# A change to a kernel

A Trainium2 kernel in Tile. Each change is traced through the code before it is run; then its result is given, and at the end why.

## The inputs

From the reference program:

~~~python
kernel_name = 'mk_xattn_seq_d4_seqx_r4_88f8f2'
~~~

The reference program's inputs, by name, type and shape:

~~~text
x: float32 [32, 128, 1024]
ctx_4096: float32 [32, 128, 1024]
mask_Bx1x4096_ff1: float32 [32, 1, 1024]
L0_xattn_W_in: float32 [384, 128]
L0_xattn_b_in: float32 [384]
L0_xattn_W_out: float32 [128, 128]
L0_xattn_b_out: float32 [128]
L1_xattn_Wq: float32 [1024, 1024]
L1_xattn_Aq: float32 [1024, 16]
L1_xattn_Bq: float32 [16, 1024]
L1_xattn_Wk: float32 [1024, 256]
L1_xattn_Ak: float32 [1024, 16]
L1_xattn_Bk: float32 [16, 256]
L1_xattn_Wv: float32 [1024, 256]
L1_xattn_Av: float32 [1024, 16]
L1_xattn_Bv: float32 [16, 256]
L1_xattn_Wo: float32 [1024, 1024]
L1_xattn_Ao: float32 [1024, 16]
L1_xattn_Bo: float32 [16, 1024]
L2_xattn_W_in: float32 [384, 128]
L2_xattn_b_in: float32 [384]
L2_xattn_W_out: float32 [128, 128]
L2_xattn_b_out: float32 [128]
L3_xattn_W1: float32 [6, 6]
L3_xattn_g1: float32 [6]
L3_xattn_b1: float32 [6]
L3_xattn_W2: float32 [3, 6]
L3_xattn_g2: float32 [3]
L3_xattn_b2: float32 [3]
L3_xattn_W3: float32 [1, 3]
L3_xattn_g3: float32 [1]
L3_xattn_b3: float32 [1]
~~~

## The kernel

This version passes the check below.

~~~python
import math
from contextlib import ExitStack
import concourse.bass as bass
import concourse.tile as tile
from concourse import mybir
from concourse.masks import make_identity
from concourse._compat import with_exitstack
F32 = mybir.dt.float32
U32 = mybir.dt.uint32
BF16 = mybir.dt.bfloat16
AF = mybir.ActivationFunctionType
ALU = mybir.AluOpType
AX = mybir.AxisListType
PSUM = bass.MemoryType.PSUM
DRAM = bass.MemoryType.DRAM
P = 128
B, C, T = 32, 128, 1024
NT = T // P
NH0, CH = 8, 64
DH0 = C // NH0
NCH = T // CH
NEG = -1000000000.0
EPS = 1e-05
NH1, NKV, HD = 32, 8, 32
KV = NKV * HD
R = 16
LORA = 2.0
KN = 30
KR = 32
TINY = 1e-20
LOWEST = -3.4028234663852886e38
CT = 2 * NT
NCK = B * NT // CT
CW = CT * KN
HALF_PI = math.pi / 2.0
def bcast(ap, axis, n):
    v = ap.unsqueeze(axis)
    shape = list(v.shape)
    shape[axis] = n
    return v.to_broadcast(shape)
@with_exitstack
def stacked_xattn_kernel(ctx: ExitStack, tc: tile.TileContext, io: dict, out: bass.AP):
    nc = tc.nc
    V, S, PE = nc.vector, nc.scalar, nc.tensor
    const = ctx.enter_context(tc.tile_pool(name="const", bufs=1))
    dram1 = ctx.enter_context(tc.tile_pool(name="dram1", bufs=1, space=DRAM))
    ident = const.tile([P, P], F32, name="ident")
    make_identity(nc, ident)
    mean_ones = const.tile([P, P], F32, name="mean_ones")
    V.memset(mean_ones, 1.0 / P)
    eps_t = const.tile([P, 1], F32, name="eps_t")
    V.memset(eps_t, EPS)
    NG = P // 4
    hl_d = dram1.tile([P, B, 2, NT * NG], BF16, name="hl_d")
    hi_d = dram1.tile([B * NT, KR, P], BF16, name="hi_d")
    quad = const.tile([P, 1], F32, name="quad")
    for q in range(4):
        V.memset(quad[32 * q : 32 * q + 32, :], 8.0 * q)
    att_d = dram1.tile([P, B * NT * KR], F32, name="att_d")
    x3_d = dram1.tile([P, B * NT * C], F32, name="x3_d")
    with ExitStack() as st:
        l3 = st.enter_context(tc.tile_pool(name="l3", bufs=1))
        kw = st.enter_context(tc.tile_pool(name="kw", bufs=2))
        kv_ = st.enter_context(tc.tile_pool(name="kv", bufs=3))
        w1p = st.enter_context(tc.tile_pool(name="w1p", bufs=1))
        pd_ps = st.enter_context(tc.tile_pool(name="pd_ps", bufs=2, space=PSUM))
        sm_ps = st.enter_context(tc.tile_pool(name="sm_ps", bufs=1, space=PSUM))
        g_ps = st.enter_context(tc.tile_pool(name="g_ps", bufs=1, space=PSUM))
        neg_one = l3.tile([P, 1], F32, name="neg_one")
        V.memset(neg_one, -1.0)
        neg_half = l3.tile([P, P], F32, name="neg_half")
        V.memset(neg_half, -0.5)
        co = l3.tile([P, B * NT * KN, 3], F32, name="co")
        cent = l3.tile([P, B * NT, 3], F32, name="cent")
        nc.sync.dma_start(cent, io["pts"].rearrange("(t p) i -> p t i", p=P))
        def small(name, n):
            t = l3.tile([P, n], F32, name=name)
            nc.sync.dma_start(t, io[name].partition_broadcast(P))
            return t
        W1, g1, b1 = small("W1", 36), small("g1", 6), small("b1", 6)
        W2, g2, b2 = small("W2", 18), small("g2", 3), small("b2", 3)
        W3, g3, b3 = small("W3", 3), small("g3", 1), small("b3", 1)
        u1 = l3.tile([P, 6, 3], F32, name="u1")
        ub = l3.tile([P, 6], F32, name="ub")
        W1v = W1.rearrange("p (j i) -> p j i", i=6)
        V.tensor_reduce(ub, W1v[:, :, 3:6], AX.X, ALU.add)
        V.tensor_scalar(ub, ub, 1.0 / 3.0, None, ALU.mult)
        V.tensor_tensor(u1, W1v[:, :, 0:3], W1v[:, :, 3:6], ALU.add)
        V.tensor_tensor(u1, u1, bcast(ub, 2, 3), ALU.subtract)
        ctab = l3.tile([P, 3, B, 3, NT], BF16, name="ctab")
        rest = l3.tile([P, B, 3, NT], F32, name="rest")
        V.tensor_copy(rest, cent.rearrange("p (b l) i -> p b i l", l=NT))
        for i in range(3):
            V.tensor_copy(ctab[:, i], rest)
            if i < 2:
                V.tensor_tensor(rest, rest, ctab[:, i], ALU.subtract)
        iota_p = l3.tile([P, 1], F32, name="iota_p")
        nc.gpsimd.iota(iota_p, pattern=[[0, 1]], base=0, channel_multiplier=1,
                       allow_small_or_imprecise_dtypes=True)
        iota_l = l3.tile([P, NT], F32, name="iota_l")
        nc.gpsimd.iota(iota_l, pattern=[[1, NT]], base=0, channel_multiplier=0,
                       allow_small_or_imprecise_dtypes=True)
        st1 = l3.tile([P, 6, NCK, 6], F32, name="st1")
        st2 = l3.tile([P, 3, NCK, 6], F32, name="st2")
        st3 = l3.tile([P, 1, NCK, 6], F32, name="st3")
        def work(tag):
            return w1p.tile([P, CW], F32, name=tag, tag=tag, bufs=2 if tag in "hqtw" else 1)
        def knn(b):
            p = kw.tile([P, T], F32, name="p")
            nc.sync.dma_start(p, io["ctx"][b])
            sq = kw.tile([P, T], F32, name="sq")
            S.activation(sq, p, AF.Square)
            xx_ps = sm_ps.tile([P, NT], F32, name="xx_ps")
            for t in range(NT):
                PE.matmul(xx_ps[:, t : t + 1], sq[:, t * P : t * P + P], neg_one, start=True, stop=True)
            idx = kw.tile([P, NT, KR], U32, name="idx")
            nxx = kw.tile([P, NT], F32, name="nxx")
            S.copy(nxx, xx_ps)
            for t in range(NT):
                pd = pd_ps.tile([P, T], F32, name="pd")
                for h in range(2):
                    s = slice(512 * h, 512 * h + 512)
                    PE.matmul(pd[:, s], p[:, t * P : t * P + P], p[:, s], start=True, stop=False)
                    PE.matmul(pd[:, s], neg_half, sq[:, s], start=False, stop=True)
                v = kv_.tile([P, T], F32, name="v")
                S.activation(v, pd, AF.Identity, bias=nxx[:, t : t + 1], scale=2.0)
                top = kv_.tile([P, 8], F32, name="top")
                for r in range(KR // 8):
                    ix = idx[:, t, 8 * r : 8 * r + 8]
                    V.max(top, v)
                    V.max_index(ix, top, v)
                    if r < KR // 8 - 1:
                        V.match_replace(v, top, v, LOWEST)
            n = slice(b * NT, (b + 1) * NT)
            ixt = kw.tile([P, NT, NG], U32, name="ixt")
            V.transpose(ixt.rearrange("p t g -> p (t g)"), idx.rearrange("p t k -> p (t k)"))
            u = kw.tile([P, NT, NG], U32, name="u")
            V.tensor_scalar(u, ixt, P - 1, None, ALU.bitwise_and)
            hl = kw.tile([P, 2, NT, NG], BF16, name="hl")
            V.tensor_copy(hl[:, 0], u)
            for q in range(4):
                h = slice(q * NG, q * NG + NG)
                nc.sync.dma_start(hi_d[n, :, h].rearrange("t k g -> k t g"), hl[h, 0])
            V.tensor_scalar(u, ixt, 7, None, ALU.logical_shift_right)
            V.tensor_scalar(hl[:, 1], u, quad, None, ALU.add)
            nc.sync.dma_start(hl_d[:, b], hl.rearrange("p e t g -> p e (t g)"))
            V.tensor_scalar(idx, idx, 7, None, ALU.logical_shift_right)
            lof = kw.tile([P, NT * KR], BF16, name="lof")
            V.tensor_copy(lof, idx.rearrange("p t k -> p (t k)"))
            el = kw.tile([P, NT * KR, NT], BF16, name="el", bufs=1)
            V.tensor_tensor(el, bcast(iota_l, 1, NT * KR), bcast(lof, 2, NT), ALU.is_equal)
            for t in range(NT):
                oh = kv_.tile([P, KN, P], BF16, name="oh", bufs=2)
                nc.sync.dma_start(
                    oh.rearrange("p k n -> p (k n)"),
                    hi_d[b * NT + t, 0:KN, :].rearrange("k n -> (k n)").partition_broadcast(P),
                )
                V.tensor_scalar(oh, oh, iota_p, None, ALU.is_equal)
                gps = g_ps.tile([P, 2, 512], F32, name="gps")
                for k in range(KN):
                    c0 = k % (KN // 2) * 3 * NT
                    for i in range(3):
                        PE.matmul(
                            gps[:, k // (KN // 2), c0 : c0 + 3 * NT],
                            oh[:, k, :],
                            ctab[:, i, b].rearrange("p i l -> p (i l)"),
                            start=(i == 0),
                            stop=(i == 2),
                        )
                sel = kv_.tile([P, KN, 3, NT], F32, name="sel", bufs=2)
                for h in range(2):
                    ks = slice(h * (KN // 2), (h + 1) * (KN // 2))
                    V.tensor_tensor(
                        sel[:, ks],
                        gps[:, h, 0 : 12 * KN].rearrange("p (k i l) -> p k i l", i=3, l=NT),
                        bcast(el[:, t * KR + ks.start : t * KR + ks.stop, :], 2, 3),
                        ALU.mult,
                    )
                V.tensor_reduce(co[:, (b * NT + t) * KN : (b * NT + t + 1) * KN, :], sel, AX.X, ALU.add)
        def atan2(dst, y, x, signed_x):
            ay, q, t = work("ay"), work("q"), work("t")
            S.activation(ay, y, AF.Abs)
            if signed_x:
                ax = work("ax")
                S.activation(ax, x, AF.Abs)
            else:
                ax = x
            V.tensor_tensor(q, ax, ay, ALU.max)
            V.reciprocal(q, q)
            V.tensor_tensor(t, ax, ay, ALU.min)
            V.tensor_tensor(q, q, t, ALU.mult)
            S.activation(q, q, AF.Arctan)
            V.tensor_tensor(t, ay, ax, ALU.is_gt)
            V.tensor_scalar(t, t, -2.0, None, ALU.mult)
            V.scalar_tensor_tensor(q, t, 1.0, q, ALU.add, ALU.mult)
            V.scalar_tensor_tensor(q, t, -HALF_PI / 2.0, q, ALU.mult, ALU.add)
            if signed_x:
                V.tensor_scalar(t, x, 0.0, -2.0, ALU.is_lt, ALU.mult)
                V.scalar_tensor_tensor(q, t, 1.0, q, ALU.add, ALU.mult)
                V.scalar_tensor_tensor(q, t, -HALF_PI, q, ALU.mult, ALU.add)
            V.tensor_scalar(t, y, 0.0, -2.0, ALU.is_lt, ALU.mult)
            V.scalar_tensor_tensor(dst, t, 1.0, q, ALU.add, ALU.mult)
        def sph(c):
            cols = slice(c * CW, c * CW + CW)
            cc = co[:, cols, :]
            rel = []
            for i in range(3):
                d = work(f"r{i}")
                V.tensor_tensor(
                    d.rearrange("p (t k) -> p t k", k=KN),
                    cc[:, :, i].rearrange("p (t k) -> p t k", k=KN),
                    bcast(cent[:, c * CT : c * CT + CT, i], 2, KN),
                    ALU.subtract,
                )
                rel.append(d)
            xr, yr, zr = rel
            s2, r2, w = work("s2"), work("rr"), work("w")
            S.activation(s2, xr, AF.Square)
            S.activation(w, yr, AF.Square)
            V.tensor_tensor(s2, s2, w, ALU.add)
            S.activation(w, zr, AF.Square)
            V.tensor_tensor(r2, s2, w, ALU.add)
            sxy = work("sxy")
            V.tensor_scalar(sxy, s2, TINY, None, ALU.max)
            S.activation(sxy, sxy, AF.Sqrt)
            V.tensor_scalar(w, r2, TINY, None, ALU.max)
            S.activation(cc[:, :, 0], w, AF.Sqrt)
            for y, x, q2 in ((zr, sxy, r2), (yr, xr, s2)):
                V.scalar_tensor_tensor(y, q2, TINY, y, ALU.is_ge, ALU.mult)
                V.scalar_tensor_tensor(x, q2, TINY, x, ALU.is_ge, ALU.mult)
                V.scalar_tensor_tensor(x, q2, TINY, x, ALU.is_lt, ALU.add)
            atan2(cc[:, :, 1], zr, sxy, False)
            atan2(cc[:, :, 2], yr, xr, True)
            for j in range(6):
                h = work("h")
                S.activation(h, cc[:, :, 0], AF.Copy, scale=u1[:, j, 0:1])
                for i in (1, 2):
                    V.scalar_tensor_tensor(h, cc[:, :, i], u1[:, j, i : i + 1], h, ALU.mult, ALU.add)
                V.bn_stats(st1[:, j, c, :], h)
        def bn_coefs(name, stats, n, g, bb):
            mv = l3.tile([P, n, 2], F32, name=f"mv_{name}")
            for j in range(n):
                V.bn_aggr(mv[:, j, :], stats[:, j, :, :].rearrange("p c s -> p (c s)"))
            mps = sm_ps.tile([P, 2 * n], F32, name=f"mps_{name}", tag="mps")
            mu = l3.tile([P, n], F32, name=f"mu_{name}")
            d = l3.tile([P, n], F32, name=f"d_{name}")
            a = l3.tile([P, n], F32, name=f"a_{name}")
            cst = l3.tile([P, n], F32, name=f"c_{name}")
            V.tensor_copy(d, mv[:, :, 0])
            PE.matmul(mps[:, 0:n], mean_ones, d, start=True, stop=True)
            V.tensor_copy(mu, mps[:, 0:n])
            V.tensor_tensor(d, d, mu, ALU.subtract)
            V.tensor_tensor(d, d, d, ALU.mult)
            V.tensor_tensor(d, d, mv[:, :, 1], ALU.add)
            PE.matmul(mps[:, n : 2 * n], mean_ones, d, start=True, stop=True)
            S.activation(a, mps[:, n : 2 * n], AF.Sqrt, bias=eps_t)
            V.reciprocal(a, a)
            V.tensor_tensor(a, a, g, ALU.mult)
            V.tensor_tensor(cst, mu, a, ALU.mult)
            V.tensor_tensor(cst, bb, cst, ALU.subtract)
            return a, cst
        def lrelu(dst, z):
            V.scalar_tensor_tensor(dst, z, 0.2, z, ALU.mult, ALU.max)
        for c in range(NCK):
            for b in (2 * c, 2 * c + 1):
                knn(b)
            if c:
                sph(c - 1)
        sph(NCK - 1)
        a1, c1 = bn_coefs("1", st1, 6, g1, b1)
        ua = l3.tile([P, 6, 3], F32, name="ua")
        V.tensor_tensor(ua, u1, bcast(a1, 2, 3), ALU.mult)
        for c in range(NCK):
            cc = co[:, c * CW : c * CW + CW, :]
            acc = [work(f"r{i}") for i in range(3)]
            for j in range(6):
                z = work("h")
                S.activation(z, cc[:, :, 0], AF.Identity, scale=ua[:, j, 0:1], bias=c1[:, j : j + 1])
                for i in (1, 2):
                    V.scalar_tensor_tensor(z, cc[:, :, i], ua[:, j, i : i + 1], z, ALU.mult, ALU.add)
                y = work("q")
                lrelu(y, z)
                for i in range(3):
                    wij = W2[:, 6 * i + j : 6 * i + j + 1]
                    if j == 0:
                        S.activation(acc[i], y, AF.Copy, scale=wij)
                    else:
                        dst = cc[:, :, i] if j == 5 else acc[i]
                        V.scalar_tensor_tensor(dst, y, wij, acc[i], ALU.mult, ALU.add)
            for i in range(3):
                V.bn_stats(st2[:, i, c, :], cc[:, :, i])
        a2, c2 = bn_coefs("2", st2, 3, g2, b2)
        for c in range(NCK):
            cc = co[:, c * CW : c * CW + CW, :]
            acc = work("r0")
            for i in range(3):
                z = work("h")
                S.activation(z, cc[:, :, i], AF.Identity, scale=a2[:, i : i + 1], bias=c2[:, i : i + 1])
                y = work("q")
                lrelu(y, z)
                if i == 0:
                    S.activation(acc, y, AF.Copy, scale=W3[:, 0:1])
                else:
                    dst = cc[:, :, 0] if i == 2 else acc
                    V.scalar_tensor_tensor(dst, y, W3[:, i : i + 1], acc, ALU.mult, ALU.add)
            V.bn_stats(st3[:, 0, c, :], cc[:, :, 0])
        a3, c3 = bn_coefs("3", st3, 1, g3, b3)
        for c in range(NCK):
            cc = co[:, c * CW : c * CW + CW, :]
            z, y = work("h"), work("q")
            S.activation(z, cc[:, :, 0], AF.Identity, scale=a3, bias=c3)
            lrelu(y, z)
            yv = y.rearrange("p (t k) -> p t k", k=KN)
            mx = kw.tile([P, CT], F32, name="mx3")
            V.tensor_reduce(mx, yv, AX.X, ALU.max)
            V.tensor_tensor(yv, yv, bcast(mx, 2, KN), ALU.subtract)
            S.activation(y, y, AF.Exp)
            sm = kw.tile([P, CT], F32, name="sm3")
            V.tensor_reduce(sm, yv, AX.X, ALU.add)
            V.reciprocal(sm, sm)
            yp = kw.tile([P, CT, KR], F32, name="yp")
            V.memset(yp[:, :, KN:KR], 0.0)
            V.tensor_tensor(yp[:, :, 0:KN], yv, bcast(sm, 2, KN), ALU.mult)
            nc.sync.dma_start(att_d[:, c * CT * KR : (c + 1) * CT * KR], yp.rearrange("p t k -> p (t k)"))
    lay = ExitStack()
    wts = lay.enter_context(tc.tile_pool(name="wts", bufs=1))
    ins = lay.enter_context(tc.tile_pool(name="ins", bufs=2))
    act = lay.enter_context(tc.tile_pool(name="act", bufs=5))
    wk = lay.enter_context(tc.tile_pool(name="wk", bufs=2))
    tn = lay.enter_context(tc.tile_pool(name="tn", bufs=4))
    mm_ps = lay.enter_context(tc.tile_pool(name="mm_ps", bufs=2, space=PSUM))
    sc_ps = lay.enter_context(tc.tile_pool(name="sc_ps", bufs=2, space=PSUM))
    tr_ps = lay.enter_context(tc.tile_pool(name="tr_ps", bufs=2, space=PSUM))
    o_ps = lay.enter_context(tc.tile_pool(name="o_ps", bufs=2, space=PSUM))
    hmask = wts.tile([P, NH0], F32, name="hmask")
    V.tensor_reduce(hmask, ident.rearrange("p (h d) -> p h d", d=DH0), AX.X, ALU.add)
    vmask = wts.tile([P, C], F32, name="vmask")
    vm = wts.tile([P, 2], F32, name="vm")
    V.tensor_reduce(vm, ident.rearrange("p (h k) -> p h k", k=CH), AX.X, ALU.add)
    V.tensor_copy(
        vmask.rearrange("p (g h d) -> p g h d", h=2, d=DH0),
        bcast(bcast(vm, 1, NH0 // 2), 3, DH0),
    )
    lw = {}
    for L in (0, 2):
        wi = wts.tile([P, 3 * C], F32, name=f"wi{L}")
        nc.sync.dma_start(wi, io[f"WiT{L}"])
        wo = wts.tile([P, C], F32, name=f"wo{L}")
        nc.sync.dma_start(wo, io[f"WoT{L}"])
        bi = wts.tile([P, 3], F32, name=f"bi{L}")
        nc.sync.dma_start(bi, io[f"bi{L}"])
        bo = wts.tile([P, 1], F32, name=f"bo{L}")
        nc.sync.dma_start(bo, io[f"bo{L}"])
        lw[L] = (wi, wo, bi, bo)
    NKB = T // P
    wq = wts.tile([P, NKB, T], F32, name="wq")
    nc.sync.dma_start(wq, io["Wq"].rearrange("(k p) n -> p k n", p=P))
    wkk = wts.tile([P, NKB, KV], F32, name="wkk")
    nc.sync.dma_start(wkk, io["Wk"].rearrange("(k p) n -> p k n", p=P))
    wv = wts.tile([P, NKB, KV], F32, name="wv")
    nc.sync.dma_start(wv, io["Wv"].rearrange("(k p) n -> p k n", p=P))
    wo1 = wts.tile([P, NKB, T], F32, name="wo1")
    nc.sync.dma_start(wo1, io["Wo"].rearrange("(k p) n -> p k n", p=P))
    for nm, w, n in (("q", wq, T), ("k", wkk, KV), ("v", wv, KV), ("o", wo1, T)):
        at = act.tile([R, T], F32, name=f"at_{nm}", tag="a4")
        nc.sync.dma_start(at, io[f"A{nm}T"])
        bt = act.tile([R, n], F32, name=f"bt_{nm}", tag="a4")
        nc.sync.dma_start(bt, io[f"B{nm}"])
        step = min(n, 512)
        for kb in range(NKB):
            lhs = at[:, kb * P : kb * P + P]
            for n0 in range(0, n, step):
                ps = mm_ps.tile([P, step], F32, name="lora_ps", tag="mm")
                PE.matmul(ps, lhs, bt[:, n0 : n0 + step], start=True, stop=True)
                V.scalar_tensor_tensor(
                    w[:, kb, n0 : n0 + step], ps, LORA, w[:, kb, n0 : n0 + step], ALU.mult, ALU.add
                )
    def softmax_rows(s, nh, scale):
        n = s.shape[2]
        S.activation(s, s, AF.Exp, scale=scale)
        sm = tn.tile([P, nh], F32, name="sm", tag=f"sm{nh}")
        V.tensor_reduce(sm, s, AX.X, ALU.add)
        V.reciprocal(sm, sm)
        V.tensor_tensor(s, s, bcast(sm, 2, n), ALU.mult)
    def transposed(s4):
        ps = tr_ps.tile([P, 4, P], F32, name="tr", tag="tr")
        for j in range(4):
            PE.transpose(ps[:, j, :], s4[:, j * P : j * P + P], ident)
        return ps
    def chunk_attention(L, cx, mrow, mbias, xin):
        wi, wo, bi, bo = lw[L]
        q = act.tile([P, T], F32, name="q", tag="a4")
        k = act.tile([P, T], F32, name="k", tag="a4")
        for n, dst in ((0, q), (1, k)):
            for h in range(2):
                ps = mm_ps.tile([P, 512], F32, name="qk_ps", tag="mm")
                PE.matmul(ps, wi[:, n * C : n * C + C], cx[:, 512 * h : 512 * h + 512], start=True, stop=True)
                S.activation(dst[:, 512 * h : 512 * h + 512], ps, AF.Identity, bias=bi[:, n : n + 1])
        vb = wk.tile([P, NCH, C], F32, name="vb", bufs=1)
        for g in range(NCH // 4):
            ps = mm_ps.tile([P, 4, C], F32, name="v_ps", tag="mm")
            for j in range(4):
                c0 = (4 * g + j) * CH
                for d in range(2):
                    PE.matmul(
                        ps[d * CH : d * CH + CH, j, :], cx[:, c0 : c0 + CH], wi[:, 2 * C : 3 * C], start=True, stop=True
                    )
            V.tensor_tensor(vb[:, 4 * g : 4 * g + 4, :], ps, bcast(vmask, 1, 4), ALU.mult)
        ot = act.tile([P, T], F32, name="ot", tag="a4")
        for h in range(2):
            ops = o_ps.tile([P, 512], F32, name="o0_ps", tag="o")
            for pr in range(NCH // 4):
                cp = h * (NCH // 2) + 2 * pr
                kb = wk.tile([P, 2, NH0, CH], F32, name="kb")
                V.tensor_tensor(
                    kb,
                    bcast(k[:, cp * CH : cp * CH + 2 * CH].rearrange("p (c n) -> p c n", n=CH), 2, NH0),
                    bcast(bcast(hmask, 1, 2), 3, CH),
                    ALU.mult,
                )
                sps = sc_ps.tile([P, NH0, CH], F32, name="s0_ps", tag="sc")
                for d in range(2):
                    PE.matmul(
                        sps[d * CH : d * CH + CH, :, :],
                        q[:, (cp + d) * CH : (cp + d) * CH + CH],
                        kb[:, d, :, :],
                        start=True,
                        stop=True,
                    )
                s = wk.tile([P, NH0, CH], F32, name="s0", tag="s", bufs=3)
                V.scalar_tensor_tensor(
                    s, sps, 1.0 / math.sqrt(DH0), bcast(mbias[:, cp // 2, :], 1, NH0), ALU.mult, ALU.add
                )
                mx = tn.tile([P, NH0], F32, name="mx0")
                V.tensor_reduce(mx, s, AX.X, ALU.max)
                V.tensor_tensor(s, s, bcast(mx, 2, CH), ALU.subtract)
                softmax_rows(s, NH0, 1.0)
                tps = transposed(s.rearrange("p h k -> p (h k)"))
                pt = wk.tile([P, 4, P], F32, name="pt0", tag="pt")
                S.copy(pt, tps)
                for d in range(2):
                    o0 = (2 * pr + d) * CH
                    for hp in range(4):
                        PE.matmul(
                            ops[hp * 32 : hp * 32 + 32, o0 : o0 + CH],
                            vb[:, cp + d, hp * 32 : hp * 32 + 32],
                            pt[:, hp, d * CH : d * CH + CH],
                            start=True,
                            stop=True,
                        )
            S.activation(ot[:, 512 * h : 512 * h + 512], ops, AF.Identity, bias=bi[:, 2:3])
        y = act.tile([P, T], F32, name="y", tag="a4")
        stt = tn.tile([P, 2, 6], F32, name="ln_st")
        for h in range(2):
            s = slice(512 * h, 512 * h + 512)
            ps = mm_ps.tile([P, 512], F32, name="out_ps", tag="mm")
            PE.matmul(ps, wo, ot[:, s], start=True, stop=True)
            V.scalar_tensor_tensor(y[:, s], ps, bo, mrow[:, s], ALU.add, ALU.mult)
            V.tensor_tensor(y[:, s], y[:, s], xin[:, s], ALU.add)
            V.bn_stats(stt[:, h, :], y[:, s])
        mv = tn.tile([P, 2], F32, name="ln_mv")
        V.bn_aggr(mv, stt.rearrange("p h s -> p (h s)"))
        rs = tn.tile([P, 1], F32, name="ln_rs")
        S.activation(rs, mv[:, 1:2], AF.Sqrt, bias=eps_t)
        V.reciprocal(rs, rs)
        V.tensor_scalar(y, y, mv[:, 0:1], rs, ALU.subtract, ALU.mult)
        return y
    def grouped_attention(x1, cxt):
        xt = act.tile([P, NKB, P], F32, name="xt", tag="a4")
        for h in range(2):
            S.copy(xt[:, 4 * h : 4 * h + 4, :], transposed(x1[:, 512 * h : 512 * h + 512]))
        qt = act.tile([P, 8, P], F32, name="qt", tag="a4")
        for G in range(2):
            ps = mm_ps.tile([P, 4, P], F32, name="q1_ps", tag="mm")
            for i in range(4):
                for kb in range(NKB):
                    PE.matmul(
                        ps[:, i, :],
                        wq[:, kb, (4 * G + i) * P : (4 * G + i) * P + P],
                        xt[:, kb, :],
                        start=(kb == 0),
                        stop=(kb == NKB - 1),
                    )
            S.copy(qt[:, 4 * G : 4 * G + 4, :], ps)
        kt = wk.tile([P, 2, P], F32, name="kt", bufs=1)
        ps = mm_ps.tile([P, 2, P], F32, name="k1_ps", tag="mm")
        for G in range(2):
            for kb in range(NKB):
                PE.matmul(
                    ps[:, G, :], wkk[:, kb, G * P : G * P + P], cxt[:, kb, :], start=(kb == 0), stop=(kb == NKB - 1)
                )
        S.copy(kt, ps)
        vt = wk.tile([P, KV], F32, name="vt", bufs=1)
        ps = mm_ps.tile([P, KV], F32, name="v1_ps", tag="mm")
        for kb in range(NKB):
            PE.matmul(ps, cxt[:, kb, :], wv[:, kb, :], start=(kb == 0), stop=(kb == NKB - 1))
        S.copy(vt, ps)
        ct = act.tile([P, 8, P], F32, name="ct", tag="a4")
        for G in range(2):
            ops = o_ps.tile([P, 4, P], F32, name="o1_ps", tag="o")
            for m in range(4):
                rows = slice(m * HD, m * HD + HD)
                sps = sc_ps.tile([P, 4, P], F32, name="s1_ps", tag="sc")
                for i in range(4):
                    PE.matmul(sps[:, i, :], qt[rows, 4 * G + i, :], kt[rows, G, :], start=True, stop=True)
                mx = tn.tile([P, 4], F32, name="mx1")
                V.tensor_reduce(mx, sps, AX.X, ALU.max)
                s = wk.tile([P, 4, P], F32, name="s1", tag="s", bufs=3)
                V.tensor_tensor(s, sps, bcast(mx, 2, P), ALU.subtract)
                softmax_rows(s, 4, 1.0 / math.sqrt(HD))
                tps = transposed(s.rearrange("p i t -> p (i t)"))
                pt = wk.tile([P, 4, P], F32, name="pt1", tag="pt")
                S.copy(pt, tps)
                g = 4 * G + m
                PE.matmul(ops[rows, :, :], vt[:, g * HD : g * HD + HD], pt, start=True, stop=True)
            S.copy(ct[:, 4 * G : 4 * G + 4, :], ops)
        x2 = act.tile([P, T], F32, name="x2", tag="a4")
        for h in range(2):
            s = slice(512 * h, 512 * h + 512)
            ps = mm_ps.tile([P, 512], F32, name="o2_ps", tag="mm")
            for kb in range(8):
                PE.matmul(ps, ct[:, kb, :], wo1[:, kb, s], start=(kb == 0), stop=(kb == 7))
            V.tensor_tensor(x2[:, s], ps, x1[:, s], ALU.add)
        return x2
    def layers(b):
        cx = ins.tile([P, T], F32, name="cx")
        nc.sync.dma_start(cx, io["ctx"][b])
        xin = ins.tile([P, T], F32, name="xin", bufs=1)
        nc.sync.dma_start(xin, io["x"][b])
        cxt = ins.tile([P, NKB, P], F32, name="cxt", bufs=1)
        nc.sync.dma_start(cxt, io["ctxT"][b].rearrange("(k p) s -> p k s", p=P))
        mrow = ins.tile([P, T], F32, name="mrow", bufs=1)
        nc.sync.dma_start(mrow, io["mask"][b].partition_broadcast(P))
        mb = ins.tile([P, NCH // 2, CH], F32, name="mb", bufs=1)
        for d in range(2):
            h = slice(d * CH, d * CH + CH)
            mv = mrow[h, :].rearrange("p (a d n) -> p a d n", d=2, n=CH)[:, :, d, :]
            V.tensor_scalar(mb[h, :, :], mv, 0.0, 1.0, ALU.is_gt, ALU.subtract)
        V.tensor_scalar(mb, mb, -NEG, None, ALU.mult)
        x1 = chunk_attention(0, cx, mrow, mb, xin)
        x2 = grouped_attention(x1, cxt)
        x3 = chunk_attention(2, cx, mrow, mb, x2)
        x3t = ins.tile([P, NT, C], F32, name="x3t")
        for h in range(2):
            S.copy(x3t[:, 4 * h : 4 * h + 4, :], transposed(x3[:, 512 * h : 512 * h + 512]))
        nc.sync.dma_start(x3_d[:, b * NT * C : (b + 1) * NT * C], x3t.rearrange("p t c -> p (t c)"))
    for b in range(B):
        layers(b)
    lay.close()
    ag = ctx.enter_context(tc.tile_pool(name="ag", bufs=1))
    ab = ctx.enter_context(tc.tile_pool(name="ab", bufs=2))
    at_ps = ctx.enter_context(tc.tile_pool(name="at_ps", bufs=2, space=PSUM))
    po_ps = ctx.enter_context(tc.tile_pool(name="po_ps", bufs=2, space=PSUM))
    iot_hi = ag.tile([P, P, NG], BF16, name="iot_hi")
    nc.gpsimd.iota(iot_hi, pattern=[[1, P], [0, NG]], base=0, channel_multiplier=0,
                   allow_small_or_imprecise_dtypes=True)
    iot_lo = ag.tile([P, 32, NG], BF16, name="iot_lo")
    nc.gpsimd.iota(iot_lo, pattern=[[1, 32], [0, NG]], base=0, channel_multiplier=0,
                   allow_small_or_imprecise_dtypes=True)
    def sums(b):
        x3t = ab.tile([P, NT, C], F32, name="x3t")
        nc.sync.dma_start(x3t, x3_d[:, b * NT * C : (b + 1) * NT * C])
        at = ab.tile([P, NT * KR], F32, name="att")
        nc.sync.dma_start(at, att_d[:, b * NT * KR : (b + 1) * NT * KR])
        hl = ab.tile([P, 2, NT, NG], BF16, name="hl")
        nc.sync.dma_start(hl.rearrange("p e t g -> p e (t g)"), hl_d[:, b])
        att = ab.tile([P, NT * KR], F32, name="attt")
        V.transpose(att, at)
        ap = ab.tile([P, 3, NT * KR], BF16, name="ap")
        for i in range(3):
            V.tensor_copy(ap[:, i, :], att)
            if i < 2:
                V.tensor_tensor(att, att, ap[:, i, :], ALU.subtract)
        for T4 in range(NT // 4):
            po = po_ps.tile([P, 4, C], F32, name="po")
            for t4 in range(4):
                t = 4 * T4 + t4
                oh = ab.tile([P, P, NG], BF16, name="oh")
                V.tensor_tensor(oh, iot_hi, bcast(hl[:, 0, t, :], 1, P), ALU.is_equal)
                wm = ab.tile([P, 32, NG], BF16, name="wm")
                V.tensor_tensor(wm, iot_lo, bcast(hl[:, 1, t, :], 1, 32), ALU.is_equal)
                wp = ab.tile([P, 3, 32, NG], BF16, name="wp")
                for i in range(3):
                    V.tensor_tensor(
                        wp[:, i, :, :], wm, bcast(ap[:, i, t * NG : (t + 1) * NG], 1, 32), ALU.mult
                    )
                ps = at_ps.tile([P, NG, 32], F32, name="at_ps")
                for g in range(NG):
                    for i in range(3):
                        PE.matmul(ps[:, g, :], oh[:, :, g], wp[:, i, :, g], start=(i == 0), stop=(i == 2))
                wt = ab.tile([P, NT, 4, NG], F32, name="wt")
                S.copy(wt, ps.rearrange("p g (q l) -> p l q g", l=NT))
                for l in range(NT):
                    PE.matmul(
                        po[:, t4, :],
                        wt[:, l, :, :].rearrange("p q g -> p (q g)"),
                        x3t[:, l, :],
                        start=(l == 0),
                        stop=(l == NT - 1),
                    )
            y = ab.tile([P, 4, C], F32, name="yo")
            V.tensor_tensor(y, po, x3t[:, 4 * T4 : 4 * T4 + 4, :], ALU.add)
            nc.sync.dma_start(out[b].rearrange("(t p) c -> p t c", p=P)[:, 4 * T4 : 4 * T4 + 4, :], y)
    for b in range(B):
        sums(b)
def kernel(**inputs):
    import numpy as np
    import concourse.bacc as bacc
    from concourse.bass_utils import run_bass_kernel_spmd
    a = {k: np.asarray(v) for k, v in inputs.items()}
    c = a["ctx_4096"]
    arrays = {
        "x": a["x"],
        "ctx": c,
        "ctxT": c.transpose(0, 2, 1),
        "pts": c[:, :3, :].transpose(0, 2, 1).reshape(B * T, 3),
        "mask": a["mask_Bx1x4096_ff1"].reshape(B, T),
    }
    for L in (0, 2):
        arrays[f"WiT{L}"] = a[f"L{L}_xattn_W_in"].T
        arrays[f"WoT{L}"] = a[f"L{L}_xattn_W_out"].T
        arrays[f"bi{L}"] = a[f"L{L}_xattn_b_in"].reshape(3, C).T
        arrays[f"bo{L}"] = a[f"L{L}_xattn_b_out"].reshape(C, 1)
    def by_blocks(w):
        return w.reshape(2, 4, 4, HD, -1).transpose(0, 2, 1, 3, 4).reshape(w.shape)
    for n in "qkvo":
        W, A, Bm = (a[f"L1_xattn_{m}{n}"] for m in "WAB")
        if n == "q":
            W, Bm = by_blocks(W.T).T, by_blocks(Bm.T).T
        if n == "o":
            W, A = by_blocks(W), by_blocks(A)
        arrays[f"W{n}"], arrays[f"A{n}T"], arrays[f"B{n}"] = W, A.T, Bm
    for n in ("W1", "g1", "b1", "W2", "g2", "b2", "W3", "g3", "b3"):
        arrays[n] = a[f"L3_xattn_{n}"].reshape(-1)
    nc = bacc.Bacc("TRN2", target_bir_lowering=False, num_devices=1)
    feed, io = {}, {}
    for name, v in arrays.items():
        v = np.ascontiguousarray(v)
        feed[f"in_{name}"] = v
        io[name] = nc.dram_tensor(f"in_{name}", v.shape, mybir.dt.from_np(v.dtype), kind="ExternalInput").ap()
    out = nc.dram_tensor("out", (B, T, C), F32, kind="ExternalOutput").ap()
    with tile.TileContext(nc) as tc:
        stacked_xattn_kernel(tc, io, out)
    r = run_bass_kernel_spmd(nc, [feed], core_ids=[0])
    return np.ascontiguousarray(np.asarray(r.results[0]["out"]).transpose(0, 2, 1))
~~~

## The check

Each version is built for the chip and then run in the instruction-level simulator with its race detector on. The run must end, and the outputs must be finite and agree with the reference within bounds. A version can fail by a data race, a semaphore race, a deadlock, NaN or inf, wrong values, a read of memory that it has not written, or a refusal by the build. The simulator fills memory that was never written with NaN and refuses most reads of bytes that still belong to an earlier tile. Tile gives a tile its slot at its first write; tiles of one tag take their slots in the order in which the code first writes them, while other ready work may be reordered; a deadlock over slots is found when the kernel is built. The race detector takes semaphore waits and drains, with what follows from them, as order. Queue order serves between TensorE's matmuls and transposes, except in the row-tile case below; on another engine it does not order a compute instruction's write after an earlier compute instruction's read, whatever the distance. It also counts as data races, when nothing orders them, two engines on one PSUM bank and 32-partition quadrant, reads included; two matmuls from different row tiles of one tiling mode into one bank and quadrant; and two Pool instructions in which different Q7 cores both read or both write the same 16 partitions, the cores being counted from each operand's start partition. A wait on an engine's compute instruction covers its earlier compute instructions. Most reads of SBUF or PSUM bytes last written under another tensor's name are refused, padding included.

## Change 1, to the kernel above

~~~diff
--- before.py
+++ after.py
@@ -325,22 +325,29 @@
     lay = ExitStack()
     wts = lay.enter_context(tc.tile_pool(name="wts", bufs=1))
     ins = lay.enter_context(tc.tile_pool(name="ins", bufs=2))
-    act = lay.enter_context(tc.tile_pool(name="act", bufs=5))
+    act = lay.enter_context(tc.tile_pool(name="act", bufs=6))
     wk = lay.enter_context(tc.tile_pool(name="wk", bufs=2))
     tn = lay.enter_context(tc.tile_pool(name="tn", bufs=4))
     mm_ps = lay.enter_context(tc.tile_pool(name="mm_ps", bufs=2, space=PSUM))
-    sc_ps = lay.enter_context(tc.tile_pool(name="sc_ps", bufs=2, space=PSUM))
+    sc_ps = lay.enter_context(tc.tile_pool(name="sc_ps", bufs=4, space=PSUM))
     tr_ps = lay.enter_context(tc.tile_pool(name="tr_ps", bufs=2, space=PSUM))
-    o_ps = lay.enter_context(tc.tile_pool(name="o_ps", bufs=2, space=PSUM))
-    hmask = wts.tile([P, NH0], F32, name="hmask")
-    V.tensor_reduce(hmask, ident.rearrange("p (h d) -> p h d", d=DH0), AX.X, ALU.add)
-    vmask = wts.tile([P, C], F32, name="vmask")
-    vm = wts.tile([P, 2], F32, name="vm")
-    V.tensor_reduce(vm, ident.rearrange("p (h k) -> p h k", k=CH), AX.X, ALU.add)
-    V.tensor_copy(
-        vmask.rearrange("p (g h d) -> p g h d", h=2, d=DH0),
-        bcast(bcast(vm, 1, NH0 // 2), 3, DH0),
-    )
+    m_half = wts.tile([P, 1], F32, name="m_half")
+    V.memset(m_half, -0.5)
+    pm = wts.tile([P, 2], F32, name="pm")
+    V.tensor_reduce(pm, ident.rearrange("p (g h d) -> p h g d", h=2, d=DH0), AX.XY, ALU.add)
+    half = wts.tile([6, P], BF16, name="half")
+    parts, left = [], NEG * math.sqrt(DH0)
+    for i in range(3):
+        m, e = math.frexp(left)
+        parts.append(math.ldexp(float(int(m * 256)), e - 8))
+        left -= parts[i]
+    assert left == 0.0
+    for d in range(2):
+        hb = wts.tile([P, 3, P], BF16, name=f"hb{d}")
+        V.memset(hb, 0.0)
+        for i in range(3):
+            V.memset(hb[:, i, d * CH : d * CH + CH], parts[i])
+            nc.sync.dma_start(half[3 * d + i : 3 * d + i + 1, :], hb[0:1, i, :])
     lw = {}
     for L in (0, 2):
         wi = wts.tile([P, 3 * C], F32, name=f"wi{L}")
@@ -351,7 +358,9 @@
         nc.sync.dma_start(bi, io[f"bi{L}"])
         bo = wts.tile([P, 1], F32, name=f"bo{L}")
         nc.sync.dma_start(bo, io[f"bo{L}"])
-        lw[L] = (wi, wo, bi, bo)
+        bk = wts.tile([P, 2], F32, name=f"bk{L}")
+        V.tensor_scalar(bk, pm, bi[:, 1:2], None, ALU.mult)
+        lw[L] = (wi, wo, bi, bo, bk)
     NKB = T // P
     wq = wts.tile([P, NKB, T], F32, name="wq")
     nc.sync.dma_start(wq, io["Wq"].rearrange("(k p) n -> p k n", p=P))
@@ -375,80 +384,104 @@
                 V.scalar_tensor_tensor(
                     w[:, kb, n0 : n0 + step], ps, LORA, w[:, kb, n0 : n0 + step], ALU.mult, ALU.add
                 )
-    def softmax_rows(s, nh, scale):
-        n = s.shape[2]
-        S.activation(s, s, AF.Exp, scale=scale)
-        sm = tn.tile([P, nh], F32, name="sm", tag=f"sm{nh}")
-        V.tensor_reduce(sm, s, AX.X, ALU.add)
-        V.reciprocal(sm, sm)
-        V.tensor_tensor(s, s, bcast(sm, 2, n), ALU.mult)
+    vbs, vts = [], []
+    for i in range(2):
+        vb = wts.tile([P, NCH, NH0 // 2, 2 * DH0 + 2], F32, name=f"vb{i}")
+        V.memset(vb, 0.0)
+        for h in range(2):
+            V.memset(vb[h * CH : h * CH + CH, :, :, 2 * DH0 + h : 2 * DH0 + h + 1], 1.0)
+        vbs.append(vb)
+        vt = wts.tile([P, NKV, HD + 1], F32, name=f"vt{i}")
+        V.memset(vt, 1.0)
+        vts.append(vt)
     def transposed(s4):
         ps = tr_ps.tile([P, 4, P], F32, name="tr", tag="tr")
         for j in range(4):
             PE.transpose(ps[:, j, :], s4[:, j * P : j * P + P], ident)
         return ps
-    def chunk_attention(L, cx, mrow, mbias, xin):
-        wi, wo, bi, bo = lw[L]
+    def weights_of(sps, nh, scale):
+        n = sps.shape[2]
+        mx = tn.tile([P, nh], F32, name="mx", tag=f"mx{nh}")
+        V.tensor_reduce(mx, sps, AX.X, ALU.max)
+        s = wk.tile([P, nh, n], F32, name="s", tag="s", bufs=3)
+        V.tensor_tensor(s, sps, bcast(mx, 2, n), ALU.subtract)
+        S.activation(s, s, AF.Exp, scale=scale)
+        pt = wk.tile([P, 4, P], F32, name="pt", tag="pt", bufs=3)
+        S.copy(pt, transposed(s.rearrange("p h k -> p (h k)")))
+        return pt
+    def chunk_attention(L, cx, mrow, mkey, xin, vb):
+        wi, wo, bi, bo, bk = lw[L]
         q = act.tile([P, T], F32, name="q", tag="a4")
-        k = act.tile([P, T], F32, name="k", tag="a4")
-        for n, dst in ((0, q), (1, k)):
-            for h in range(2):
-                ps = mm_ps.tile([P, 512], F32, name="qk_ps", tag="mm")
-                PE.matmul(ps, wi[:, n * C : n * C + C], cx[:, 512 * h : 512 * h + 512], start=True, stop=True)
-                S.activation(dst[:, 512 * h : 512 * h + 512], ps, AF.Identity, bias=bi[:, n : n + 1])
-        vb = wk.tile([P, NCH, C], F32, name="vb", bufs=1)
-        for g in range(NCH // 4):
-            ps = mm_ps.tile([P, 4, C], F32, name="v_ps", tag="mm")
-            for j in range(4):
-                c0 = (4 * g + j) * CH
-                for d in range(2):
+        k = wk.tile([P, 2, T], F32, name="k")
+        for h in range(2):
+            s = slice(512 * h, 512 * h + 512)
+            ps = mm_ps.tile([P, 512], F32, name="q_ps", tag="mm")
+            PE.matmul(ps, wi[:, 0:C], cx[:, s], start=True, stop=True)
+            S.activation(q[:, s], ps, AF.Identity, bias=bi[:, 0:1])
+            ps = mm_ps.tile([P, 512], F32, name="k_ps", tag="mm")
+            PE.matmul(ps, wi[:, C : 2 * C], cx[:, s], start=True, stop=True)
+            for e in range(2):
+                S.activation(k[:, e, s], ps, AF.Identity, bias=bk[:, e : e + 1], scale=pm[:, e : e + 1])
+        wvh = wi[:, 2 * C : 3 * C].rearrange("p (g h d) -> p h g d", h=2, d=DH0)
+        for g in range(2):
+            ps = mm_ps.tile([P, NCH // 2, NH0 // 2, DH0], F32, name="v_ps", tag="mm")
+            for j in range(NCH // 2):
+                c0 = (g * (NCH // 2) + j) * CH
+                for e in range(2):
                     PE.matmul(
-                        ps[d * CH : d * CH + CH, j, :], cx[:, c0 : c0 + CH], wi[:, 2 * C : 3 * C], start=True, stop=True
+                        ps[e * CH : e * CH + CH, j, :, :], cx[:, c0 : c0 + CH], wvh[:, e], start=True, stop=True
                     )
-            V.tensor_tensor(vb[:, 4 * g : 4 * g + 4, :], ps, bcast(vmask, 1, 4), ALU.mult)
+            for e in range(2):
+                h = slice(e * CH, e * CH + CH)
+                S.copy(vb[h, g * (NCH // 2) : (g + 1) * (NCH // 2), :, e * DH0 : (e + 1) * DH0], ps[h])
         ot = act.tile([P, T], F32, name="ot", tag="a4")
         for h in range(2):
-            ops = o_ps.tile([P, 512], F32, name="o0_ps", tag="o")
-            for pr in range(NCH // 4):
-                cp = h * (NCH // 2) + 2 * pr
-                kb = wk.tile([P, 2, NH0, CH], F32, name="kb")
-                V.tensor_tensor(
-                    kb,
-                    bcast(k[:, cp * CH : cp * CH + 2 * CH].rearrange("p (c n) -> p c n", n=CH), 2, NH0),
-                    bcast(bcast(hmask, 1, 2), 3, CH),
-                    ALU.mult,
-                )
-                sps = sc_ps.tile([P, NH0, CH], F32, name="s0_ps", tag="sc")
+            sps = [sc_ps.tile([P, 4, 2, CH], F32, name="s0_ps", tag="sc") for g in range(4)]
+            for pr in range(4):
                 for d in range(2):
-                    PE.matmul(
-                        sps[d * CH : d * CH + CH, :, :],
-                        q[:, (cp + d) * CH : (cp + d) * CH + CH],
-                        kb[:, d, :, :],
-                        start=True,
-                        stop=True,
-                    )
-                s = wk.tile([P, NH0, CH], F32, name="s0", tag="s", bufs=3)
-                V.scalar_tensor_tensor(
-                    s, sps, 1.0 / math.sqrt(DH0), bcast(mbias[:, cp // 2, :], 1, NH0), ALU.mult, ALU.add
-                )
-                mx = tn.tile([P, NH0], F32, name="mx0")
-                V.tensor_reduce(mx, s, AX.X, ALU.max)
-                V.tensor_tensor(s, s, bcast(mx, 2, CH), ALU.subtract)
-                softmax_rows(s, NH0, 1.0)
-                tps = transposed(s.rearrange("p h k -> p (h k)"))
-                pt = wk.tile([P, 4, P], F32, name="pt0", tag="pt")
-                S.copy(pt, tps)
-                for d in range(2):
-                    o0 = (2 * pr + d) * CH
-                    for hp in range(4):
+                    t0 = (8 * h + 2 * pr + d) * CH
+                    for g in range(4):
+                        r = slice(32 * g, 32 * g + 32)
                         PE.matmul(
-                            ops[hp * 32 : hp * 32 + 32, o0 : o0 + CH],
-                            vb[:, cp + d, hp * 32 : hp * 32 + 32],
-                            pt[:, hp, d * CH : d * CH + CH],
+                            sps[g][d * CH : d * CH + CH, pr, :, :],
+                            q[r, t0 : t0 + CH],
+                            k[r, :, t0 : t0 + CH],
+                            start=(pr == 0),
+                            stop=False,
+                        )
+            for g in range(4):
+                PE.matmul(sps[g], half, bcast(mkey[:, 4 * h : 4 * h + 4, :], 2, 2), start=False, stop=True)
+            on = wk.tile([P, 4, C], F32, name="on")
+            for g in range(4):
+                pt = weights_of(sps[g].rearrange("p a e n -> p (a e) n"), NH0, 1.0 / math.sqrt(DH0))
+                if g % 2 == 0:
+                    ops = mm_ps.tile([P, 2, 4, 2 * DH0 + 2], F32, name="o0_ps", tag="mm")
+                for pr in range(4):
+                    for d in range(2):
+                        PE.matmul(
+                            ops[d * CH : d * CH + CH, g % 2, pr, :],
+                            pt[:, pr, d * CH : d * CH + CH],
+                            vb[:, 8 * h + 2 * pr + d, g, :],
                             start=True,
                             stop=True,
                         )
-            S.activation(ot[:, 512 * h : 512 * h + 512], ops, AF.Identity, bias=bi[:, 2:3])
+                if g % 2 == 1:
+                    rc = tn.tile([P, 2, 4, 2], F32, name="rc0")
+                    V.reciprocal(rc, ops[:, :, :, 2 * DH0 :])
+                    for j in range(2):
+                        c0 = (g - 1 + j) * 2 * DH0
+                        V.tensor_tensor(
+                            on[:, :, c0 : c0 + 2 * DH0].rearrange("p a (e d) -> p a e d", d=DH0),
+                            ops[:, j, :, 0 : 2 * DH0].rearrange("p a (e d) -> p a e d", d=DH0),
+                            bcast(rc[:, j], 3, DH0),
+                            ALU.mult,
+                        )
+            S.activation(
+                ot[:, 512 * h : 512 * h + 512],
+                transposed(on.rearrange("p a c -> p (a c)")),
+                AF.Identity,
+                bias=bi[:, 2:3],
+            )
         y = act.tile([P, T], F32, name="y", tag="a4")
         stt = tn.tile([P, 2, 6], F32, name="ln_st")
         for h in range(2):
@@ -456,16 +489,16 @@
             ps = mm_ps.tile([P, 512], F32, name="out_ps", tag="mm")
             PE.matmul(ps, wo, ot[:, s], start=True, stop=True)
             V.scalar_tensor_tensor(y[:, s], ps, bo, mrow[:, s], ALU.add, ALU.mult)
-            V.tensor_tensor(y[:, s], y[:, s], xin[:, s], ALU.add)
+            nc.gpsimd.tensor_tensor(y[:, s], y[:, s], xin[:, s], ALU.add)
             V.bn_stats(stt[:, h, :], y[:, s])
         mv = tn.tile([P, 2], F32, name="ln_mv")
         V.bn_aggr(mv, stt.rearrange("p h s -> p (h s)"))
         rs = tn.tile([P, 1], F32, name="ln_rs")
-        S.activation(rs, mv[:, 1:2], AF.Sqrt, bias=eps_t)
-        V.reciprocal(rs, rs)
+        nc.gpsimd.tensor_scalar(rs, mv[:, 1:2], EPS, None, ALU.add)
+        nc.gpsimd.tensor_tensor(rs, rs, m_half, ALU.pow)
         V.tensor_scalar(y, y, mv[:, 0:1], rs, ALU.subtract, ALU.mult)
         return y
-    def grouped_attention(x1, cxt):
+    def grouped_attention(x1, cxt, vt):
         xt = act.tile([P, NKB, P], F32, name="xt", tag="a4")
         for h in range(2):
             S.copy(xt[:, 4 * h : 4 * h + 4, :], transposed(x1[:, 512 * h : 512 * h + 512]))
@@ -482,7 +515,7 @@
                         stop=(kb == NKB - 1),
                     )
             S.copy(qt[:, 4 * G : 4 * G + 4, :], ps)
-        kt = wk.tile([P, 2, P], F32, name="kt", bufs=1)
+        kt = wk.tile([P, 2, P], F32, name="kt")
         ps = mm_ps.tile([P, 2, P], F32, name="k1_ps", tag="mm")
         for G in range(2):
             for kb in range(NKB):
@@ -490,30 +523,34 @@
                     ps[:, G, :], wkk[:, kb, G * P : G * P + P], cxt[:, kb, :], start=(kb == 0), stop=(kb == NKB - 1)
                 )
         S.copy(kt, ps)
-        vt = wk.tile([P, KV], F32, name="vt", bufs=1)
-        ps = mm_ps.tile([P, KV], F32, name="v1_ps", tag="mm")
+        ps = mm_ps.tile([P, NKV, HD], F32, name="v1_ps", tag="mm")
         for kb in range(NKB):
             PE.matmul(ps, cxt[:, kb, :], wv[:, kb, :], start=(kb == 0), stop=(kb == NKB - 1))
-        S.copy(vt, ps)
+        S.copy(vt[:, :, 0:HD], ps)
+        on = act.tile([P, 2, 4, 4, HD], F32, name="on1", tag="a4")
         ct = act.tile([P, 8, P], F32, name="ct", tag="a4")
         for G in range(2):
-            ops = o_ps.tile([P, 4, P], F32, name="o1_ps", tag="o")
+            sps = [sc_ps.tile([P, 4, P], F32, name="s1_ps", tag="sc") for m in range(4)]
+            for i in range(4):
+                for m in range(4):
+                    r = slice(m * HD, m * HD + HD)
+                    PE.matmul(sps[m][:, i, :], qt[r, 4 * G + i, :], kt[r, G, :], start=True, stop=True)
             for m in range(4):
-                rows = slice(m * HD, m * HD + HD)
-                sps = sc_ps.tile([P, 4, P], F32, name="s1_ps", tag="sc")
+                pt = weights_of(sps[m], 4, 1.0 / math.sqrt(HD))
+                if m % 2 == 0:
+                    ops = mm_ps.tile([P, 2, 4, HD + 1], F32, name="o1_ps", tag="mm")
                 for i in range(4):
-                    PE.matmul(sps[:, i, :], qt[rows, 4 * G + i, :], kt[rows, G, :], start=True, stop=True)
-                mx = tn.tile([P, 4], F32, name="mx1")
-                V.tensor_reduce(mx, sps, AX.X, ALU.max)
-                s = wk.tile([P, 4, P], F32, name="s1", tag="s", bufs=3)
-                V.tensor_tensor(s, sps, bcast(mx, 2, P), ALU.subtract)
-                softmax_rows(s, 4, 1.0 / math.sqrt(HD))
-                tps = transposed(s.rearrange("p i t -> p (i t)"))
-                pt = wk.tile([P, 4, P], F32, name="pt1", tag="pt")
-                S.copy(pt, tps)
-                g = 4 * G + m
-                PE.matmul(ops[rows, :, :], vt[:, g * HD : g * HD + HD], pt, start=True, stop=True)
-            S.copy(ct[:, 4 * G : 4 * G + 4, :], ops)
+                    PE.matmul(ops[:, m % 2, i, :], pt[:, i, :], vt[:, 4 * G + m, :], start=True, stop=True)
+                if m % 2 == 1:
+                    rc = tn.tile([P, 2, 4], F32, name="rc1")
+                    V.reciprocal(rc, ops[:, :, :, HD])
+                    V.tensor_tensor(
+                        on[:, G, :, m - 1 : m + 1, :].rearrange("p i m d -> p m i d"),
+                        ops[:, :, :, 0:HD],
+                        bcast(rc, 3, HD),
+                        ALU.mult,
+                    )
+            S.copy(ct[:, 4 * G : 4 * G + 4, :], transposed(on[:, G].rearrange("p i m d -> p (i m d)")))
         x2 = act.tile([P, T], F32, name="x2", tag="a4")
         for h in range(2):
             s = slice(512 * h, 512 * h + 512)
@@ -525,22 +562,24 @@
     def layers(b):
         cx = ins.tile([P, T], F32, name="cx")
         nc.sync.dma_start(cx, io["ctx"][b])
-        xin = ins.tile([P, T], F32, name="xin", bufs=1)
+        xin = ins.tile([P, T], F32, name="xin")
         nc.sync.dma_start(xin, io["x"][b])
-        cxt = ins.tile([P, NKB, P], F32, name="cxt", bufs=1)
+        cxt = ins.tile([P, NKB, P], F32, name="cxt")
         nc.sync.dma_start(cxt, io["ctxT"][b].rearrange("(k p) s -> p k s", p=P))
-        mrow = ins.tile([P, T], F32, name="mrow", bufs=1)
+        mrow = ins.tile([P, T], F32, name="mrow")
         nc.sync.dma_start(mrow, io["mask"][b].partition_broadcast(P))
-        mb = ins.tile([P, NCH // 2, CH], F32, name="mb", bufs=1)
+        mk = ins.tile([6, NCH // 2, CH], F32, name="mk")
         for d in range(2):
-            h = slice(d * CH, d * CH + CH)
-            mv = mrow[h, :].rearrange("p (a d n) -> p a d n", d=2, n=CH)[:, :, d, :]
-            V.tensor_scalar(mb[h, :, :], mv, 0.0, 1.0, ALU.is_gt, ALU.subtract)
-        V.tensor_scalar(mb, mb, -NEG, None, ALU.mult)
-        x1 = chunk_attention(0, cx, mrow, mb, xin)
-        x2 = grouped_attention(x1, cxt)
-        x3 = chunk_attention(2, cx, mrow, mb, x2)
-        x3t = ins.tile([P, NT, C], F32, name="x3t")
+            nc.sync.dma_start(
+                mk[3 * d : 3 * d + 3],
+                io["mask"][b].rearrange("(a d n) -> d a n", d=2, n=CH)[d].partition_broadcast(3),
+            )
+        mkey = ins.tile([6, NCH // 2, CH], BF16, name="mkey")
+        V.tensor_scalar(mkey, mk, 0.0, None, ALU.is_le)
+        x1 = chunk_attention(0, cx, mrow, mkey, xin, vbs[0])
+        x2 = grouped_attention(x1, cxt, vts[b % 2])
+        x3 = chunk_attention(2, cx, mrow, mkey, x2, vbs[1])
+        x3t = ins.tile([P, NT, C], F32, name="x3t", bufs=1)
         for h in range(2):
             S.copy(x3t[:, 4 * h : 4 * h + 4, :], transposed(x3[:, 512 * h : 512 * h + 512]))
         nc.sync.dma_start(x3_d[:, b * NT * C : (b + 1) * NT * C], x3t.rearrange("p t c -> p (t c)"))
~~~

### Trace

1. Hunks in order.
- Pools: `act` 5→6, `sc_ps` 2→4, `o_ps` removed; new `m_half`, `pm`, `half` [6,128] bf16, `hb0/1`; `hmask`, `vmask` removed.
- `bk{L}` = `pm`·key bias.
- Persistent `vb0/1` [P,16,4,34], `vt0/1` [P,8,33]; `weights_of`; new score, mask and output matmuls; `k` [P,2,T].
- Residual add and rstd move to GpSimd.
- `grouped_attention`: `kt` two slots, four `sps` tiles, `on1`.
- `layers`: inputs double-buffered, `mk`, `mkey`, `x3t` bufs=1.

2. PSUM space. `mm` 2 banks, `sc` 4, `tr` 2: 8 of 8. `v_ps` is 8·4·16=512 fp32, `o0_ps` 2·4·34=272, `o1_ps` 264, `s0_ps` 4·2·64=512. Each fits one bank.

3. SBUF space, bytes per partition.
- `wts`: wq 32768, wo1 32768, wkk+wv 16384, wi 3072, wo 1024, vb 2·8704=17408, vt 2112, hb 1536, half 256, nine small tiles about 300 to 1150 with padding: at most about 108500.
- `ins`: cx, xin, cxt, mrow 4·8192=32768, mk 4096, mkey 2048, x3t 4096: 43008.
- `act`: 6·4096=24576.
- `wk`: k 16384, s 6144, pt 6144, on 4096, kt 2048: 34816.
- `tn`: about 1500 to 4100; `const` about 1300.

The sum lies between 210900 and 216300. The Trainium skill, SBUF — State Buffer, gives 224 KiB less 16 KiB scratch, about 208 KiB. The total is within 5 KiB, so step 4 adds it exactly.

4. Exact sum, each small tile rounded to 32 bytes.
- `wts`: 107328 for the large tiles (32768+32768+16384+3072+1024+17408+2112+1536+256), plus m_half, pm, 2 bi, 2 bo, 2 bk = 8·32=256: 107584.
- `tn`, four slots each: mx8 32, mx4 32, rc0 64, rc1 32, ln_st 64, ln_mv 32, ln_rs 32 = 288·4=1152.
- `const`: 512+512+32+32=1088.

Total: 107584+43008+24576+34816+1152+1088=212224, which is about 600 bytes under about 212,800. With small tiles rounded to 128 bytes, `tn` becomes 3584 and the total passes 215000. The rounding unit is not decided by the printed lines. With 32 bytes the kernel fits narrowly.

5. `half`. NEG·4 = −4e9 = m·2^32 with m=−0.93132. int(−238.4)=−238 gives −238·2^24=−3992977408, leaving −7022592. Then m=−0.83716 at e=23, −214·2^15=−7012352, leaving −10240. That is −0.625·2^14, −160·2^6=−10240, leaving 0. The assert holds, and each part has at most 8 significant bits, exact in bf16. Rows 0..5 of `half` are each written by a bf16-to-bf16 DMA, all 128 columns, after `V.memset(hb, 0.0)`. DMA destinations start at partitions 0..5; the compute read starts at partition 0.

6. `pm` and `k`. Column index g·32+h·16+d summed over g, d gives pm[p,h]=1 when (p//16)%2==h. `k[:, e, s]` = pm·ps + pm·bias, zero on the other head of the pair. Contracting `q[r]` with `k[r, :, ...]` over 32 partitions gives head 2g+e in slot e. Both halves of `k` are written before the scores read them.

7. Score accumulation. Does a `start=True` destroy another open group? In bank `sps[g]`:
- pr=0, d=0 clears bits on quadrants 0-1 and writes columns 0..127.
- pr=0, d=1 clears quadrants 2-3 only.
- pr=1..3 have `start=False` and write columns 128..511, whose bits are clear.

The Trainium skill, PSUM — Partial Sum Buffer, names this idiom: one `first_mm` per bank and quadrant, disjoint columns, and later writes overwrite. After pr=3 all bits are set, so the mask matmul adds on all 128×512 elements.

Mask index: chunk 8h+2pr+d = 2a+d with a=4h+pr, which `mkey[:, 4h:4h+4]` supplies. `half` rows 3d..3d+2 are nonzero only on columns d·64.., so query partitions of half d take `mk[3d:3d+3]`. After `scale=1/4` the masked term is −1e9, as before. `is_le 0` is the complement of `is_gt 0`. The values agree.

8. Row tiles on one bank. The score matmuls into `sps[g]` read partitions 32g..32g+31, K=32, M=64: row tile g, and each g has its own bank. The mask matmul `PE.matmul(sps[g], half, ...)` has K=6 from partition 0, so row tile 0, and M=128. For g=1..3 it writes a bank just written from row tile g. Is that a conflict? The check counts different row tiles "of one tiling mode". The scores run as 32×64 tiles and the mask matmul as 32×128, so the modes differ and that clause is not met. The check also says queue order serves "except in the row-tile case below". Tile gives two TensorE instructions queue order only. The Trainium skill, TensorE: Matmul & The Clock Gate, states that matmuls start and end in program order; whether a change of tiling mode drains the array, the Trainium skill does not say. The distance is short: the last score into `sps[3]` is followed by three mask matmuls, then its own. The point is closed only by the differing column size, 64 against 128.

9. Slot reuse of `sc`. A new `sps[g]` is written only after the release of the slot's earlier tile, which follows the VectorE reads in `weights_of`. Those reads waited on the mask matmul. Four live tiles need four slots, which are present. In `grouped_attention` `sps[m]` is written from row tile m alone; `start=True` on each i clears bits only, and nothing accumulates.

10. Values path. `ps[e*64.., j]` holds keys × (g,d) of head parity e, copied to `vb[h, chunk, :, e*16:(e+1)*16]`. The other columns stay 0 from the memset, with 1.0 in column 32+h. In `weights_of`, `s` columns are (pr,e,n), so transpose block j=pr puts (e,n) on partitions and (d,query) on the free axis. `pt[:, pr, d*64..]` × `vb[:, 8h+2pr+d, g]` gives head e values at e·16 and sums at 32+e. Each sum is at least 1 because the maximum is subtracted. `on` column (g−1+j)·32+e·16 is channel (2(g−1+j)+e)·16. `transposed(on)` gives channels × tokens pr·128+d·64+q. All of `on` is written at g=1 and g=3.

11. Grouped path. `vt` column 32 stays 1.0. `ops[:, m%2, i]` is queries × 33. `on[:, G, i, m]` transposes per i into partitions (m,d) of block 4G+i, the layout the old `ops[rows]` had.

12. Slots of `a4`, `mm`, `tr`. `grouped_attention` uses the `a4` tiles x1, xt, qt, on1, ct, x2, six at most against six slots. While `ops` holds one `mm` slot across g, g+1, `weights_of` needs only `tr`, `s` and `pt`. No cycle forms.

13. GpSimd. Operands `y`, `xin`, `mv`, `rs`, `m_half` are all SBUF, on 128 partitions from 0, so each core keeps its own 16 partitions. VectorE accesses to `y` and `rs` get Tile's cross-engine waits. On `ALU.pow` for GpSimd the Trainium skill does not say. var+1e-5 is positive, so the power is finite.

14. Weighing. No fault is certain on the printed lines. Possible ones, in the order met: refusal for SBUF space (about 600 bytes of margin, step 4) or for `pow` on GpSimd; then a bank conflict at the mask matmul. The riskiest new access is `PE.matmul(sps[g], half, ...)`. Its values are closed by `start=(pr == 0)`, and its ordering by the 128-column output, a different tiling mode from the scores. The forecast is a pass, with moderate confidence.

Verdict before the run: it passes the check (chance of passing: 57 in 100).

### Result

The version passed the check. It also gave the right result on a Trainium2 chip.

## Why change 1 passed

A near version failed with a data race:

~~~text
PsumBankConflict: PSUM bank conflict (core 0): PE WRITE(s0_ps_34487) and the earlier PE WRITE(s0_ps_34487) both use PSUM bank 2, partitions 0-31, and nothing orders them: the earlier instruction is PE instruction #47435 and engine PE is only synchronized with PE instructions through #47417. PSUM collision: two Tensor Engine matmuls from different row tiles (stationary operands at SBUF partitions 0 and 32, tiling mode 32x64) write the same PSUM bank quadrant (partitions 0-63 and 0-63) without ordering. The PE array runs different row tiles of one tiling mode concurrently; on trn2 this is NRT error 1004 (PSUM_COLLISION) at 4 or more fp32 columns per matmul and silently wrong sums at 1-2 column [cut]
~~~

From that version to this one (the hunks that bear on the fault; one other is left out):

~~~diff
--- before.py
+++ after.py
@@ -330,7 +330,6 @@
     tn = lay.enter_context(tc.tile_pool(name="tn", bufs=4))
     mm_ps = lay.enter_context(tc.tile_pool(name="mm_ps", bufs=2, space=PSUM))
-    sc_ps = lay.enter_context(tc.tile_pool(name="sc_ps", bufs=2, space=PSUM))
+    sc_ps = lay.enter_context(tc.tile_pool(name="sc_ps", bufs=4, space=PSUM))
     tr_ps = lay.enter_context(tc.tile_pool(name="tr_ps", bufs=2, space=PSUM))
-    o_ps = lay.enter_context(tc.tile_pool(name="o_ps", bufs=2, space=PSUM))
     m_half = wts.tile([P, 1], F32, name="m_half")
     V.memset(m_half, -0.5)
@@ -438,42 +437,44 @@
         ot = act.tile([P, T], F32, name="ot", tag="a4")
         for h in range(2):
-            on = wk.tile([P, 4, C], F32, name="on")
-            for pr in range(NCH // 4):
-                a = h * (NCH // 4) + pr
-                sps = sc_ps.tile([P, NH0, CH], F32, name="s0_ps", tag="sc")
+            sps = [sc_ps.tile([P, 4, 2, CH], F32, name="s0_ps", tag="sc") for g in range(4)]
+            for pr in range(4):
                 for d in range(2):
-                    t0 = (2 * a + d) * CH
-                    for g in range(NH0 // 2):
+                    t0 = (8 * h + 2 * pr + d) * CH
+                    for g in range(4):
                         r = slice(32 * g, 32 * g + 32)
                         PE.matmul(
-                            sps[d * CH : d * CH + CH, 2 * g : 2 * g + 2, :],
+                            sps[g][d * CH : d * CH + CH, pr, :, :],
                             q[r, t0 : t0 + CH],
                             k[r, :, t0 : t0 + CH],
-                            start=True,
+                            start=(pr == 0),
                             stop=False,
                         )
-                PE.matmul(sps, half, bcast(mkey[:, a, :], 1, NH0), start=False, stop=True)
-                pt = weights_of(sps, NH0, 1.0 / math.sqrt(DH0))
-                if pr % 2 == 0:
-                    ops = o_ps.tile([P, 2, NH0 // 2, 2 * DH0 + 2], F32, name="o0_ps", tag="o")
-                for d in range(2):
-                    for hp in range(NH0 // 2):
+            for g in range(4):
+                PE.matmul(sps[g], half, bcast(mkey[:, 4 * h : 4 * h + 4, :], 2, 2), start=False, stop=True)
+            on = wk.tile([P, 4, C], F32, name="on")
+            for g in range(4):
+                pt = weights_of(sps[g].rearrange("p a e n -> p (a e) n"), NH0, 1.0 / math.sqrt(DH0))
+                if g % 2 == 0:
+                    ops = mm_ps.tile([P, 2, 4, 2 * DH0 + 2], F32, name="o0_ps", tag="mm")
+                for pr in range(4):
+                    for d in range(2):
                         PE.matmul(
-                            ops[d * CH : d * CH + CH, pr % 2, hp, :],
-                            pt[:, hp, d * CH : d * CH + CH],
-                            vb[:, 2 * a + d, hp, :],
+                            ops[d * CH : d * CH + CH, g % 2, pr, :],
+                            pt[:, pr, d * CH : d * CH + CH],
+                            vb[:, 8 * h + 2 * pr + d, g, :],
                             start=True,
                             stop=True,
                         )
-                if pr % 2 == 1:
-                    o = ops.rearrange("p a h n -> p (a h) n")
-                    rc = tn.tile([P, NH0, 2], F32, name="rc0")
-                    V.reciprocal(rc, o[:, :, 2 * DH0 :])
-                    V.tensor_tensor(
-                        on[:, pr - 1 : pr + 1, :].rearrange("p a (h e d) -> p (a h) e d", e=2, d=DH0),
-                        o[:, :, 0 : 2 * DH0].rearrange("p h (e d) -> p h e d", d=DH0),
-                        bcast(rc, 3, DH0),
-                        ALU.mult,
-                    )
+                if g % 2 == 1:
+                    rc = tn.tile([P, 2, 4, 2], F32, name="rc0")
+                    V.reciprocal(rc, ops[:, :, :, 2 * DH0 :])
+                    for j in range(2):
+                        c0 = (g - 1 + j) * 2 * DH0
+                        V.tensor_tensor(
+                            on[:, :, c0 : c0 + 2 * DH0].rearrange("p a (e d) -> p a e d", d=DH0),
+                            ops[:, j, :, 0 : 2 * DH0].rearrange("p a (e d) -> p a e d", d=DH0),
+                            bcast(rc[:, j], 3, DH0),
+                            ALU.mult,
+                        )
             S.activation(
                 ot[:, 512 * h : 512 * h + 512],
~~~

The score matmuls of `chunk_attention` contract over 32 partitions, `q[r, ...]` against `k[r, :, ...]` with `r = slice(32 * g, 32 * g + 32)`, so each g is a different row tile of mode 32x64. The deciding rule is in the message and in the Trainium skill, PSUM — Partial Sum Buffer: different row tiles of one tiling mode may not write one bank and quadrant without ordering.

The near version wrote all four g into one tile, `sps[d * CH : d * CH + CH, 2 * g : 2 * g + 2, :]`. The message names that tile, `s0_ps_34487`, stationary partitions 0 and 32 and output partitions 0-63: g=0 and g=1 at d=0.

This version allocates `sps = [sc_ps.tile(...) for g in range(4)]`, 4·2·64 = 512 fp32 each, one bank per row tile. `bufs=4` holds the four live tiles, and the two banks come from the removed `o_ps`: 2+4+2 = 8.

`start=(pr == 0)` clears the written-bits once per bank and quadrant, pr=1..3 overwrite disjoint columns, and the mask matmul then adds everywhere. That matmul reads from partition 0 into every `sps[g]`, but with 128 output partitions, likely outside the message's "one tiling mode". The chip run gave the right result.

The trace in hindsight. The forecast was right. Step 8 decided it: "each g has its own bank", with step 7 closing the accumulation flags and step 2 the eight banks. Step 3 is wrong in its small figures: `wts` has eight small tiles, not nine, and its lower figure for `tn`, about 1500, and its figure for `const`, about 1300, lie above the 1152 and 1088 that step 4 counts. Step 12 leaves out that `weights_of` also takes an `mx` tile from `tn`. Neither slip changes the forecast. Step 4's recount stands: 107584+43008+24576+34816+1152+1088 = 212224, about 600 under about 212,800.

Three points rested on guesses: the 32-byte rounding in step 4, the differing tiling mode of the mask matmul in step 8, and `ALU.pow` on GpSimd in step 13. The result settles that the kernel fits, that the detector raises no conflict at `PE.matmul(sps[g], half, ...)`, and that `pow` builds and gave right values on the chip. It does not show whether a mode change drains the array.

To carry over. When a change slices a matmul's operands into 32-partition row tiles, list the PSUM bank and quadrant that each row tile writes, and check that no two row tiles of one tiling mode share one without ordering. Then recount banks against `bufs` and check that each bank and quadrant with an open accumulation gets a single `start=True`.
